# Graph network layers: edge-masked attention, relational mean convolution, and a gated output

A Trainium2 kernel in raw Bass, and a series of changes to it. Each change is traced through the code, then its result is given.

The sync engine streams 72 weight pieces into the slots of `raw`, four pieces per matrix in the order of `SEQUENCE`. The tensor engine multiplies the pieces into the PSUM accumulators `acc[0]` and `acc[1]` (two chunks of the last matrix into `side`), and uses `turn` and `side` for transposes, scores, counts and message sums. The vector and scalar engines evacuate PSUM, add biases, and compute the normalisations, softmax, means and gate, while the GpSimd engine builds constants, edge codes and masks. The engines are ordered against each other by explicit semaphores: `raw_landed` counts arrivals per slot, `piece_used` counts consumed pieces, `taken` counts evacuations, and named semaphores cover the remaining steps. At the end `outT` is transposed into PSUM, copied to `out_rows` and stored in three transfers that together raise `out_landed` to 48.

## The inputs

The reference program's inputs, by name, type and shape:

~~~text
x: float32 [96, 1024]
src: int32 [1632]
dst: int32 [1632]
edge_type_5: int32 [1632]
edge_type_8: int32 [1632]
L0_gnn_edge_type_weights: float32 [4]
L0_gnn_wq: float32 [1024, 1024]
L0_gnn_bq: float32 [1024]
L0_gnn_wk: float32 [1024, 1024]
L0_gnn_bk: float32 [1024]
L0_gnn_wv: float32 [1024, 1024]
L0_gnn_bv: float32 [1024]
L0_gnn_wiq: float32 [1024, 1024]
L0_gnn_biq: float32 [1024]
L0_gnn_wik: float32 [1024, 1024]
L0_gnn_bik: float32 [1024]
L0_gnn_wiv: float32 [1024, 1024]
L0_gnn_biv: float32 [1024]
L0_gnn_wo: float32 [1024, 1024]
L0_gnn_bo: float32 [1024]
L1_gnn_weight: float32 [8, 1024, 1024]
L1_gnn_root: float32 [1024, 1024]
L1_gnn_bias: float32 [1024]
L1_gnn_w_gate: float32 [2048, 1024]
L1_gnn_b_gate: float32 [1024]
~~~

## The kernel

This version passes the check below. Parts that the changes do not touch are left out, as marked.

~~~python
from contextlib import ExitStack
import numpy as np
import concourse.bass as bass
from concourse import mybir
F32 = mybir.dt.float32
F32R = mybir.dt.float32r
F16 = mybir.dt.float16
I32 = mybir.dt.int32
ALU = mybir.AluOpType
ACT = mybir.ActivationFunctionType
AX = mybir.AxisListType
P = 128
LN_EPS = 1e-5
NO_EDGE = -1e30
WQ, WK, WIQ, WIK, WV, WIV, WO, ROOT, REL0 = range(9)
RELATIONS = 8
WG_X, WG_U = REL0 + RELATIONS, REL0 + RELATIONS + 1
PIECES = 4
SEQUENCE = [WQ, WK, WIQ, WIK, WV, WIV, WO, ROOT, WG_X, *range(REL0, REL0 + RELATIONS), WG_U]
KINDS = [0, 2, 1, 3]
SLOTS = 6
B_Q, B_K, B_IQ, B_IK, B_V, B_IV, B_O, B_U, B_Z = range(9)
TAKEN = [WQ, WK, WIQ, WIK, WV, WIV, WO, REL0 + RELATIONS - 1]
def gnn_kernel(nc, x, weights, biases, edge_columns, edge_rows, type_weights, out):
    N, D = x.shape
    C = D // P
    HALF = D // 2
    CH = C // 2
    R = RELATIONS
    HEADS = 16
    HD = D // HEADS
    HH = HEADS // 2
    HQ = HH // 2
    EP = edge_columns.shape[0]
    EC = edge_columns.shape[1] // 4
    E = EP * EC
    BANK_CHUNKS = EC // 4
    SCALE = float(HD) ** -0.5
    N_PIECES = PIECES * len(SEQUENCE)
    TW = N * CH
    NB = biases.shape[0]
    assert D == 1024 and N % 32 == 0 and N <= P and EC == 16 and EP <= P
    assert weights.shape[0] == N_PIECES
    with ExitStack() as ctx:
        def sb(name, shape, dt=F32):
            return ctx.enter_context(nc.sbuf_tensor(name, shape, dt))
        def sem(name):
            return ctx.enter_context(nc.semaphore(name))
        raw = sb("raw", [P, SLOTS, CH * HALF])
        x_sb = sb("x_sb", [N, D])
        rows = sb("rows", [N, D])
        v2 = sb("v2", [P, D])
        out_rows = sb("out_rows", [N, D])
        hT = sb("hT", [P, C * N])
        qT = sb("qT", [P, C * N])
# ... lines 56 to 61 left out
        baseT = sb("baseT", [P, C * N])
        outT = sb("outT", [P, C * N])
        mean = sb("mean", [P, C, R * N])
        centredT, squareT, h2T = qT, q2T, kT
# ... lines 66 to 76 left out
        bias_cols = sb("bias_cols", [P, NB * C])
        ident = sb("ident", [P, P])
        ones = sb("ones", [P, P], F32R)
        pow_args = sb("pow_args", [N, 2])
# ... lines 81 to 107 left out
        acc = [ctx.enter_context(nc.psum_tensor(f"acc{i}", [P, 2, HALF], F32)) for i in range(2)]
        turn = ctx.enter_context(nc.psum_tensor("turn", [P, 2, HALF], F32))
        side = ctx.enter_context(nc.psum_tensor("side", [P, 2, HALF], F32))
# ... lines 111 to 116 left out
        out_landed = sem("out_landed")
        piece_used = sem("piece_used")
        consts_ready = sem("consts_ready")
        vec = sem("vec")
# ... lines 121 to 170 left out
        mixed = sem("mixed")
        mix_ready = sem("mix_ready")
        rows_turned = sem("rows_turned")
        chunks_summed = sem("chunks_summed")
        mean_shown = sem("mean_shown")
        centred = sem("centred")
        r_ready = sem("r_ready")
        squared = sem("squared")
        squares_summed = sem("squares_summed")
        var_shown = sem("var_shown")
        var_ready = sem("var_ready")
        x1_diag_ready = sem("x1_diag_ready")
        x1_scale_shown = sem("x1_scale_shown")
        h2_ready = sem("h2_ready")
        root_taken = sem("root_taken")
        msgs_high = sem("msgs_high")
        msgs_low = sem("msgs_low")
        sums_shown = sem("sums_shown")
        mean_ready = sem("mean_ready")
        tanh_ready = sem("tanh_ready")
        gate_ready = sem("gate_ready")
        z_taken = sem("z_taken")
        z_shown = sem("z_shown")
        out_made = sem("out_made")
        out_turned = sem("out_turned")
        out_ready = sem("out_ready")
        out_first = sem("out_first")
        out_last = sem("out_last")
        def edges(k):
            return edge_f[:, k * EC:(k + 1) * EC]
        src_f, dst_f, type5_f, type8_f = (edges(k) for k in range(4))
        tmp = [edge_tmp[:, k * EC:(k + 1) * EC] for k in range(6)]
        key_f, rel_key_f, code_e, base_f, dup_f, zero_f = tmp
        def first_piece(m):
            return PIECES * SEQUENCE.index(m)
        def done_at(m, b):
            return first_piece(m) + 3 + b
        def taken_at(m, b):
            return 2 * TAKEN.index(m) + b + 1
        def bank(t, b):
            return t[:, b, 0:TW]
        def half(t, b):
            return t[:, b * TW:(b + 1) * TW]
        def cols(t, b):
            return t[:, b * HALF:(b + 1) * HALF]
        def fourth(t, q):
            return t[:, q * D // 4:(q + 1) * D // 4]
        def h_turn(q):
            return (turn, acc[1])[q // 2][:, q % 2, 0:2 * N]
        def by_chunk(ap):
            return ap.rearrange("p (c n) -> p c n", n=N)
        def bias_of(m, b):
            at = m * C + b * CH
            return bias_cols[:, at:at + CH].rearrange("p (c a) -> p c a", a=1).to_broadcast([P, CH, N])
        block = ctx.enter_context(nc.Block())
        @block.sync
        def _(sp):
            def fetch(n):
                where = PIECES * SEQUENCE[n // PIECES] + KINDS[n % PIECES]
                if n >= SLOTS:
                    sp.wait_ge(piece_used, n - SLOTS + 1)
                sp.dma_start(raw[:, n % SLOTS, :], weights[where]).then_inc(raw_landed[n % SLOTS], 16)
            sp.dma_start(cols(x_sb, 0), cols(x, 0)).then_inc(x_landed[0], 16)
            for n in range(N_PIECES):
                fetch(n)
            sp.wait_ge(out_first, 2)
            sp.dma_start(cols(out, 0), cols(out_rows, 0)).then_inc(out_landed, 16)
            sp.wait_ge(out_last, 1)
            sp.dma_start(out[:, D - P:D], out_rows[:, D - P:D]).then_inc(out_landed, 16)
            sp.wait_ge(out_landed, 48)
        @block.gpsimd
        def _(gp):
            own = [0]
            def step(ins):
                own[0] += 1
                ins.then_inc(pool, 1)
                gp.wait_ge(pool, own[0])
            step(gp.memset(ident[:, :], 0.0))
            gp.affine_select(out=ident[:, :], in_=ident[:, :], compare_op=ALU.not_equal, fill=1.0, base=0,
                             pattern=[[-1, P]], channel_multiplier=1).then_inc(consts_ready, 1)
            gp.memset(ones[:, :].bitcast(F32), 1.0).then_inc(consts_ready, 1)
            gp.memset(ones_f[:, :], 1.0).then_inc(consts_ready, 1)
            gp.memset(inv_width[:, :], 1.0 / D).then_inc(consts_ready, 1)
            gp.memset(pow_args[:, 0:1], LN_EPS).then_inc(consts_ready, 1)
            gp.memset(pow_args[:, 1:2], -0.5).then_inc(consts_ready, 1)
            gp.iota(iota_i, [[1, R * N]], base=0, channel_multiplier=0).then_inc(iota_made, 1)
            gp.wait_ge(consts_ready, 6)
            def inverse_root():
                gp.tensor_tensor(moments[:, 3:4], moments[:, 2:3], pow_args[:, 1:2],
                                 ALU.pow).then_inc(scale_ready, 1)
            gp.wait_ge(moments_ready, 1)
            step(gp.tensor_tensor(moments[:, 2:3], moments[:, 1:2], pow_args[:, 0:1], ALU.add))
            inverse_root()
            step(gp.memset(key_mul[:, :], 1.0))
            gp.memset(key_mul[0:1, :], float(N)).then_inc(edges_ready, 1)
            gp.wait_ge(edges_landed, 16)
            step(gp.tensor_copy(edge_f[:, :], edge_i[:, :]))
            step(gp.tensor_scalar(zero_f, src_f, float(N), None, ALU.mult))
            gp.tensor_tensor(key_f, zero_f, dst_f, ALU.add).then_inc(edges_ready, 1)
            step(gp.tensor_scalar(dup_f, type8_f, float(N), None, ALU.mult))
            gp.tensor_tensor(rel_key_f, dup_f, dst_f, ALU.add).then_inc(edges_ready, 1)
            step(gp.tensor_scalar(zero_f, type5_f, 0.0, 4.0, ALU.is_equal, ALU.mult))
            step(gp.tensor_tensor(code_e, type5_f, zero_f, ALU.add))
            step(gp.iota(base_i[:, :], [[8, EC]], base=8, channel_multiplier=0))
            step(gp.tensor_copy(base_f, base_i[:, :]))
            step(gp.tensor_tensor(code_e, code_e, base_f, ALU.add))
            gp.wait_ge(keys_compared, 4)
            gp.affine_select(out=same_key[:, :, :], in_=same_key[:, :, :], compare_op=ALU.is_gt, fill=0.0,
                             base=0, pattern=[[0, EC], [1, EP]], channel_multiplier=-1).then_inc(same_masked, 1)
            gp.wait_ge(dup_found, 1)
            step(gp.tensor_scalar(zero_f, dup_f, 0.0, None, ALU.is_equal))
            gp.tensor_tensor(code_e, code_e, zero_f, ALU.mult).then_inc(code_ready, 1)
            gp.wait_ge(code_decoded, 1)
            gp.wait_ge(type_w_ready, 1)
            step(gp.tensor_scalar(code_m[:, 0, :], code_f[:, :], 0.0, 4.0, ALU.is_equal, ALU.mult))
            step(gp.tensor_tensor(code_m[:, 1, :], code_m[:, 0, :], ident[0:N, 0:N], ALU.mult))
            step(gp.tensor_tensor(code_m[:, 0, :], code_f[:, :], code_m[:, 1, :], ALU.add))
            gp.tensor_scalar(mask[:, :], code_m[:, 0, :], 0.0, NO_EDGE, ALU.is_equal, ALU.mult).then_inc(pool, 1)
            for k in range(4):
                gp.tensor_scalar(mask_t[:, k, :], code_m[:, 0, :], float(k + 1), tw[:, 12 + k:13 + k],
                                 ALU.is_equal, ALU.mult).then_inc(pool, 1)
            own[0] += 5
            gp.wait_ge(pool, own[0])
            for k in range(3):
                step(gp.tensor_tensor(mask[:, :], mask[:, :], mask_t[:, k, :], ALU.add))
            gp.tensor_tensor(mask[:, :], mask[:, :], mask_t[:, 3, :], ALU.add).then_inc(mask_ready, 1)
            gp.wait_ge(var_ready, 1)
            inverse_root()
        @block.scalar
        def _(act):
            act.dma_start(cols(x_sb, 1), cols(x, 1)).then_inc(x_landed[1], 16)
            act.dma_start(bias_rows[:, :], biases.rearrange("m (c p) -> (m c) p", p=P)).then_inc(bias_landed, 16)
            act.dma_start(row_i, edge_rows).then_inc(rows_landed, 16)
            act.dma_start(edge_i[:, :], edge_columns).then_inc(edges_landed, 16)
            act.dma_start(tw_in[:, :], type_weights.to_broadcast([N, 4])).then_inc(types_landed, 16)
            act.wait_ge(bias_turned, 1)
            act.activation(bias_cols[:, :], acc[1][:, 1, 0:NB * C], ACT.Copy).then_inc(bias_ready, 1)
            for q in range(4):
                act.wait_ge(h_turned, q + 1)
                act.activation(rT[:, 2 * q * N:2 * (q + 1) * N], h_turn(q), ACT.Copy).then_inc(h_ready, 1)
            act.wait_ge(rows_landed, 16)
            act.activation(row_h, row_i, ACT.Copy).then_inc(row_ready, 1)
            act.wait_ge(iota_made, 1)
            act.activation(node_iota[:, :], iota_i, ACT.Copy).then_inc(iota_ready, 1)
            act.wait_ge(types_landed, 16)
            act.activation(tw[:, 0:4], tw_in[:, :], ACT.Abs).then_inc(soft, 1)
# ... lines 317 to 321 left out
            def exponentials(h):
                act.wait_ge(shifted, h + 1)
                span = attn[:, h * HH * N:(h + 1) * HH * N]
                act.activation(span, span, ACT.Exp).then_inc(exp_ready, 1)
            def take_attn(h):
                act.wait_ge(attn_turned, h + 1)
                act.activation(attnT[:, h * HH * N:(h + 1) * HH * N].rearrange("p (b m) -> p b m", b=2),
                               (side, turn)[h][0:N, :, 0:HQ * N], ACT.Copy).then_inc(attn_taken, 1)
            def take_v2(b):
                act.wait_ge(v2_turned, b + 1)
                act.activation(cols(v2, b)[0:N, :], turn[0:N, b, :], ACT.Copy).then_inc(v2_ready, 1)
            def take_mix(b):
                act.wait_ge(mixed, b + 1)
                act.activation(half(hT, b), bank(turn, b), ACT.Copy).then_inc(mix_ready, 1)
            exponentials(0)
            exponentials(1)
            take_attn(0)
            take_attn(1)
            take_v2(0)
            take_v2(1)
            take_mix(0)
            take_mix(1)
            for b in range(2):
                act.wait_ge(centred, b + 1)
                act.activation(half(hT, b), half(centredT, b), ACT.Relu).then_inc(r_ready, 1)
            for b in range(2):
                act.activation(half(squareT, b), half(centredT, b), ACT.Square).then_inc(squared, 1)
            act.wait_ge(counted, EC)
            for b in range(2):
                act.activation(half(counts, b), side[0:N, b, 0:TW], ACT.Copy).then_inc(counts_taken, 1)
            act.wait_ge(totals_shown, 1)
            act.activation(per_count[:, :].rearrange("p (b n) -> p b n", b=2), side[:, :, 0:TW],
                           ACT.Copy).then_inc(totals_taken, 1)
            for b in range(2):
                act.wait_ge(rows_turned, b + 1)
                act.activation(cols(msgs[0], b), turn[0:N, b, :], ACT.Copy).then_inc(msgs_high, 1)
            for b in range(2):
                act.wait_ge(taken, taken_at(TAKEN[-1], b))
                act.activation(half(gateT, b), half(uT, b), ACT.Tanh).then_inc(tanh_ready, 1)
            act.wait_ge(out_turned, 1)
            act.activation(fourth(out_rows, 0), turn[0:N, 0, 0:D // 4], ACT.Copy).then_inc(out_first, 1)
            act.wait_ge(out_turned, 2)
            act.activation(out_rows[:, HALF:D - P], turn[0:N, 1, 0:3 * P], ACT.Copy).then_inc(out_ready, 1)
            act.wait_ge(out_ready, 1)
            act.dma_start(out[:, HALF:D - P], out_rows[:, HALF:D - P]).then_inc(out_landed, 16)
            act.wait_ge(out_landed, 48)
        @block.vector
        def _(dve):
            own = [0]
            def step(ins):
                own[0] += 1
                ins.then_inc(vec, 1)
                dve.wait_ge(vec, own[0])
            def take(m, b, dst, bias):
                dve.wait_ge(piece_used, done_at(m, b))
                a = acc[1 if SEQUENCE.index(m) % 2 or m >= ROOT else 0]
                dve.tensor_tensor(by_chunk(half(dst, b)), by_chunk(bank(a, b)), bias_of(bias, b),
                                  ALU.add).then_inc(taken, 1)
            def take_both(m, dst, bias):
                for b in range(2):
                    take(m, b, dst, bias)
            def aggregate():
                own[0] += 2
                dve.wait_ge(vec, own[0])
                return dve.bn_aggr(moments[:, 0:2], stats[:, :, :])
            for b in range(2):
                dve.wait_ge(x_landed[b], 16)
                dve.bn_stats(stats[:, b, :], cols(x_sb, b)).then_inc(vec, 1)
            aggregate().then_inc(moments_ready, 1)
            dve.wait_ge(moments_ready, 1)
            for q in range(4):
                dve.tensor_scalar(fourth(rows, q), fourth(x_sb, q), moments[:, 0:1], 0.0,
                                  ALU.subtract, ALU.max).then_inc(normed, 1)
            dve.wait_ge(scale_ready, 1)
            dve.tensor_scalar(scale_diag[:, :], ident[0:N, 0:N], moments[:, 3:4], None,
                              ALU.mult).then_inc(diag_ready, 1)
            dve.wait_ge(bias_ready, 1)
# ... lines 399 to 402 left out
            def compare_keys(r):
                dve.wait_ge(keys_shown, r + 1)
                if r == 0:
                    dve.wait_ge(edges_ready, 2)
                shown = (turn, side)[r]
                for b in range(2):
                    c = (2 * r + b) * BANK_CHUNKS
                    key = key_f[:, c:c + BANK_CHUNKS].rearrange("p (c a) -> p c a", a=1)
                    dve.tensor_tensor(same_key[:, c:c + BANK_CHUNKS, :],
                                      shown[0:EP, b, 0:BANK_CHUNKS * EP].rearrange("p (c e) -> p c e", e=EP),
                                      key.to_broadcast([EP, BANK_CHUNKS, EP]),
                                      ALU.is_equal).then_inc(keys_compared, 1)
            def one_hot(dst, node, done):
                dve.tensor_tensor(dst[:, :, :],
                                  node_iota[:, 0:N].rearrange("p (a n) -> p a n", a=1).to_broadcast([EP, EC, N]),
                                  node.rearrange("p (c a) -> p c a", a=1).to_broadcast([EP, EC, N]),
                                  ALU.is_equal).then_inc(done, 1)
# ... lines 420 to 423 left out
            dve.wait_ge(scale_taken, 1)
            scale_of_chunks = scale_all[:, :].rearrange("p (a n) -> p a n", a=1).to_broadcast([P, CH, N])
            dve.wait_ge(h_ready, 4)
            for b in range(2):
                dve.tensor_tensor(by_chunk(half(hT, b)), by_chunk(half(rT, b)), scale_of_chunks,
                                  ALU.mult).then_inc(h_scaled, 1)
            def take_scaled(m, b, dst, bias):
                dve.wait_ge(piece_used, done_at(m, b))
                step(dve.tensor_tensor(by_chunk(half(dst, b)), by_chunk(bank(acc[0], b)), scale_of_chunks, ALU.mult))
                dve.tensor_tensor(by_chunk(half(dst, b)), by_chunk(half(dst, b)), bias_of(bias, b),
                                  ALU.add).then_inc(taken, 1)
            dve.wait_ge(iota_ready, 1)
            one_hot(src_hot, src_f, src_hot_ready)
            one_hot(dst_hot, dst_f, dst_equal)
            take_scaled(WQ, 0, qT, B_Q)
            dve.wait_ge(same_masked, 1)
            dve.tensor_reduce(dup_f, same_key[:, :, :], AX.X, ALU.max).then_inc(dup_found, 1)
            take_scaled(WQ, 1, qT, B_Q)
            dve.wait_ge(code_ready, 1)
            dve.wait_ge(dst_equal, 1)
# ... lines 444 to 447 left out
            def take_codes(r):
                dve.wait_ge(codes_shown, r + 1)
                dve.tensor_reduce(code_m[:, r, :],
                                  (side, turn)[r][0:N, :, 0:TW].rearrange("p b (c d) -> p d b c", d=N), AX.XY,
                                  ALU.max).then_inc(codes_taken, 1)
            def rel_one_hot(c):
                dve.tensor_scalar(rel_hot[:, c, :], node_iota[:, :], rel_key_f[:, c:c + 1], None,
                                  ALU.is_equal).then_inc(rel_hot_ready, 1)
# ... lines 456 to 470 left out
            def head_rows(h):
                return attn[:, h * HH * N:(h + 1) * HH * N].rearrange("p (j m) -> p j m", m=N)
            def spread(t, h):
                return t[:, h * HH:(h + 1) * HH].rearrange("p (j a) -> p j a", a=1).to_broadcast([N, HH, N])
# ... lines 475 to 489 left out
            def divide_by_sums(h):
                dve.wait_ge(exp_ready, h + 1)
                span = slice(h * HH, (h + 1) * HH)
                step(dve.tensor_reduce(row_sum[:, span], head_rows(h), AX.X, ALU.add))
                dve.reciprocal(row_inv[:, span], row_sum[:, span]).then_inc(inv_ready, 1)
                dve.wait_ge(inv_ready, h + 1)
                dve.tensor_tensor(head_rows(h), head_rows(h), spread(row_inv, h), ALU.mult).then_inc(probs_ready, 1)
# ... lines 497 to 504 left out
            def sum_chunks(to, src, done):
                dve.tensor_reduce(chunk_sum[:, to, :], src.rearrange("p (c n) -> p n c", n=N), AX.X,
                                  ALU.add).then_inc(done, 1)
            sum_chunks(0, xT, vec)
            own[0] += 1
            for b in range(2):
                dve.wait_ge(piece_used, done_at(WO, b))
                if b == 0:
                    sum_chunks(1, bank(acc[0], b), vec)
# ... lines 514 to 519 left out
                dve.tensor_tensor(half(xT, b), bank(acc[0], b), half(xT, b), ALU.add).then_inc(taken, 1)
            dve.wait_ge(taken, taken_at(WO, 1))
            dve.wait_ge(mean_shown, 1)
            for b in range(2):
                dve.tensor_tensor(by_chunk(half(centredT, b)), by_chunk(half(xT, b)),
                                  turn[:, 0, 0:N].rearrange("p (a n) -> p a n", a=1).to_broadcast([P, CH, N]),
                                  ALU.subtract).then_inc(centred, 1)
            dve.wait_ge(squared, 2)
            sum_chunks(3, squareT, squares_summed)
            dve.wait_ge(var_shown, 1)
            dve.tensor_scalar(moments[:, 2:3], turn[0:N, 1, 0:1], LN_EPS, None, ALU.add).then_inc(var_ready, 1)
            dve.wait_ge(scale_ready, 2)
            dve.tensor_scalar(x1_diag[:, :], ident[0:N, 0:N], moments[:, 3:4], None,
                              ALU.mult).then_inc(x1_diag_ready, 1)
            dve.wait_ge(x1_scale_shown, 1)
            step(dve.tensor_copy(x1_scale[:, :], turn[:, 1, 0:N]))
            x1_scales = x1_scale[:, :].rearrange("p (a n) -> p a n", a=1).to_broadcast([P, CH, N])
            dve.wait_ge(r_ready, 2)
            for b in range(2):
# ... lines 539 to 542 left out
            def invert_counts(q):
                span = per_count[:, q * 2 * N:(q + 1) * 2 * N]
                dve.reciprocal(span, span).then_inc(per_count_ready, 1)
            def take_root(b):
                dve.wait_ge(piece_used, done_at(ROOT, b))
                step(dve.tensor_tensor(by_chunk(half(uT, b)), by_chunk(bank(acc[1], b)), x1_scales, ALU.mult))
                dve.tensor_tensor(by_chunk(half(uT, b)), by_chunk(half(uT, b)), bias_of(B_U, b),
                                  ALU.add).then_inc(root_taken, 1)
            invert_counts(0)
            for b in range(2):
                dve.wait_ge(msgs_high, b + 1)
                dve.tensor_tensor(cols(msgs[1], b), turn[0:N, b, :], cols(msgs[0], b).bitcast(F32),
                                  ALU.subtract).then_inc(msgs_low, 1)
            take_root(0)
# ... lines 557 to 561 left out
            def take_sums(c):
                dve.wait_ge(sums_shown, c + 1)
                for b in range(2):
                    dve.tensor_tensor(mean[:, c, b * TW:(b + 1) * TW], bank((turn, side)[c % 2], b),
                                      half(per_count, b), ALU.mult).then_inc(mean_ready, 1)
            for c in range(C):
                take_sums(c)
            for b in range(2):
                dve.wait_ge(piece_used, done_at(WG_X, b))
                dve.tensor_tensor(by_chunk(half(outT, b)), by_chunk(bank(acc[0], b)), bias_of(B_Z, b),
                                  ALU.add).then_inc(z_taken, 1)
            for b in range(2):
                dve.tensor_tensor(half(baseT, b), half(xT, b), half(h2T, b), ALU.add).then_inc(vec, 1)
            own[0] += 2
            dve.wait_ge(root_taken, 2)
            for b in range(2):
                dve.wait_ge(piece_used, done_at(TAKEN[-1], b))
                dve.tensor_tensor(half(uT, b), bank(acc[1], b), half(uT, b), ALU.add).then_inc(taken, 1)
            dve.wait_ge(z_taken, 2)
            for b in range(2):
                dve.wait_ge(tanh_ready, b + 1)
                step(dve.tensor_tensor(half(gateT, b), half(gateT, b), half(h2T, b), ALU.subtract))
                step(dve.tensor_tensor(half(outT, b), half(gateT, b), half(outT, b), ALU.mult))
                step(dve.tensor_tensor(half(baseT, b), half(baseT, b), half(outT, b), ALU.add))
            def make_out(z, first, chunks):
                span = slice(first * N, (first + chunks) * N)
                step(dve.tensor_tensor(outT[:, span], z, gateT[:, span], ALU.mult))
                dve.tensor_tensor(outT[:, span], outT[:, span], baseT[:, span], ALU.add).then_inc(out_made, 1)
            dve.wait_ge(piece_used, done_at(WG_U, 0))
            make_out(bank(acc[0], 0), 0, CH)
            dve.wait_ge(z_shown, 1)
            make_out(acc[0][:, 1, 0:2 * N], CH, 2)
            dve.wait_ge(z_shown, 2)
            make_out(side[:, 0, 0:N], CH + 2, 1)
            dve.wait_ge(z_shown, 3)
            make_out(side[:, 1, 0:N], CH + 3, 1)
            dve.wait_ge(out_turned, 1)
            dve.tensor_copy(fourth(out_rows, 1), acc[1][0:N, 1, 0:D // 4]).then_inc(out_first, 1)
            dve.wait_ge(out_turned, 3)
            dve.tensor_copy(out_rows[:, D - P:D], acc[1][0:N, 0, 0:P]).then_inc(out_last, 1)
        @block.tensor
        def _(pe):
            def piece(n, moving, a, opens=True, closes=True):
                s, kind = n % SLOTS, KINDS[n % PIECES]
                b, k0 = kind // 2, CH * (kind % 2)
                pe.wait_ge(raw_landed[s], 16 * (n // SLOTS + 1))
                for c in range(CH):
                    for k in range(CH):
                        for g in range(2):
                            at = k * HALF + c * P + g * HD
                            mm = pe.matmul(a[g * HD:(g + 1) * HD, b, c * N:(c + 1) * N], raw[:, s, at:at + HD],
                                           moving(k0 + k), start=opens and k0 == 0 and c == 0 and k == 0,
                                           stop=closes and k0 > 0 and c == CH - 1 and k == CH - 1)
                mm.then_inc(piece_used, 1)
            def of(t):
                return lambda k: t[:, k * N:(k + 1) * N]
            def turn_rows(dst, b, src, done):
                for c in range(CH):
                    t = pe.transpose(dst[:, b, c * N:(c + 1) * N],
                                     src[:, (b * CH + c) * P:(b * CH + c + 1) * P], ident[0:N, 0:N])
                t.then_inc(done, 1)
            def turn_columns(dst, b, src, done):
                for c in range(CH):
                    t = pe.transpose(dst[0:N, b, c * P:(c + 1) * P],
                                     src[:, (b * CH + c) * N:(b * CH + c + 1) * N], ident[:, :])
                t.then_inc(done, 1)
            def show_keys(r):
                if r == 0:
                    pe.wait_ge(edges_ready, 1)
                    pe.wait_ge(row_ready, 1)
                else:
                    pe.wait_ge(x_biased, 2)
                w = BANK_CHUNKS * EP
                for b in range(2):
                    mm = pe.matmul((turn, side)[r][0:EP, b, 0:w], key_mul[:, :],
                                   row_h[:, (2 * r + b) * w:(2 * r + b + 1) * w], start=True, stop=True)
                mm.then_inc(keys_shown, 1)
            def show_codes(r):
                if r == 0:
                    pe.wait_ge(keys_compared, 4)
                    pe.wait_ge(src_hot_ready, 1)
                    pe.wait_ge(dst_hot_ready, 1)
                for j in range(EC // 2):
                    c = r * EC // 2 + j
                    mm = pe.matmul((side, turn)[r][0:N, j // CH, (j % CH) * N:(j % CH + 1) * N], src_hot[:, c, :],
                                   dst_hot[:, c, :], start=True, stop=True)
                mm.then_inc(codes_shown, 1)
            def count(c):
                if c == 0:
                    pe.wait_ge(attn_taken, 1)
                    pe.wait_ge(rel_hot_ready, EC)
                for b in range(2):
                    mm = pe.matmul(side[0:N, b, 0:TW], src_hot[:, c, :], rel_hot[:, c, b * TW:(b + 1) * TW],
                                   start=c == 0, stop=c == EC - 1)
                mm.then_inc(counted, 1)
            def show_scores(h):
                pe.wait_ge(taken, taken_at(WIK, h))
                if h == 0:
                    pe.wait_ge(codes_taken, 2)
                for j in range(HQ):
                    for odd in range(2):
                        rows_ = slice(odd * HD, (odd + 1) * HD)
                        at = slice((h * HQ + j) * N, (h * HQ + j + 1) * N)
                        mm = pe.matmul((side, turn)[h][0:N, odd, j * N:(j + 1) * N], q2T[rows_, at], k2T[rows_, at],
                                       start=True, stop=True)
                mm.then_inc(scores_shown, 1)
            def turn_attn(h):
                pe.wait_ge(probs_ready, h + 1)
                for j in range(HH):
                    t = pe.transpose((side, turn)[h][0:N, j // HQ, (j % HQ) * N:(j % HQ + 1) * N],
                                     attn[:, (h * HH + j) * N:(h * HH + j + 1) * N], ident[0:N, 0:N])
                t.then_inc(attn_turned, 1)
            def turn_v2(b):
                pe.wait_ge(taken, taken_at(WIV, b))
                if b == 0:
                    pe.wait_ge(attn_taken, 2)
                turn_columns(turn, b, kT, v2_turned)
            def mix_values(h):
                pe.wait_ge(v2_ready, h + 1)
                for j in range(HQ):
                    for odd in range(2):
                        head = h * HH + 2 * j + odd
                        at = (h * HH + odd * HQ + j) * N
                        mm = pe.matmul(turn[odd * HD:(odd + 1) * HD, h, j * N:(j + 1) * N],
                                       v2[0:N, head * HD:(head + 1) * HD], attnT[:, at:at + N],
                                       start=True, stop=True)
                mm.then_inc(mixed, 1)
# ... lines 689 to 692 left out
            pe.wait_ge(bias_landed, 16)
            pe.transpose(acc[1][:, 1, 0:NB * C], bias_rows[:, :], ident[0:NB * C, 0:NB * C]).then_inc(bias_turned, 1)
            for q in range(4):
                pe.wait_ge(normed, q + 1)
# ... lines 697 to 720 left out
            n = first_piece(WIQ)
            pe.wait_ge(taken, taken_at(WQ, 0))
            piece(n, of(qT), acc[0])
            pe.wait_ge(taken, taken_at(WQ, 1))
            piece(n + 1, of(qT), acc[0])
            piece(n + 2, of(qT), acc[0])
            piece(n + 3, of(qT), acc[0])
            n = first_piece(WIK)
            pe.wait_ge(taken, taken_at(WK, 0))
            piece(n, of(kT), acc[1])
            pe.wait_ge(taken, taken_at(WK, 1))
            piece(n + 1, of(kT), acc[1])
            piece(n + 2, of(kT), acc[1])
            piece(n + 3, of(kT), acc[1])
            n = first_piece(WV)
            pe.wait_ge(taken, taken_at(WIQ, 1))
            piece(n, of(hT), acc[0])
            show_scores(0)
# ... lines 739 to 742 left out
            n = first_piece(WIV)
            pe.wait_ge(taken, taken_at(WV, 0))
            piece(n, of(qT), acc[1])
            piece(n + 1, of(qT), acc[1])
            turn_attn(0)
            turn_attn(1)
            pe.wait_ge(taken, taken_at(WV, 1))
            piece(n + 2, of(qT), acc[1])
            piece(n + 3, of(qT), acc[1])
# ... lines 752 to 766 left out
            def average(to, part, first, last):
                for g in range(2):
                    mm = pe.matmul(to[g * HD:(g + 1) * HD, :], inv_width[:, :], chunk_sum[:, part, :], start=first,
                                   stop=last)
                return mm
            pe.wait_ge(chunks_summed, 1)
            average(turn[:, 0, 0:N], 0, True, False)
            count(5)
            pe.wait_ge(chunks_summed, 2)
            average(turn[:, 0, 0:N], 2, False, True).then_inc(mean_shown, 1)
            for c in range(6, EC):
                count(c)
            def sum_messages(c):
# ... lines 780 to 786 left out
                for s in range(2):
                    for b in range(2):
                        mm = pe.matmul(bank((turn, side)[c % 2], b), msgs[s][:, c * P:(c + 1) * P], half(counts, b),
                                       start=s == 0, stop=s == 1)
                mm.then_inc(sums_shown, 1)
            n = first_piece(ROOT)
            pe.wait_ge(r_ready, 1)
            piece(n, of(hT), acc[1])
            pe.wait_ge(squares_summed, 1)
            pe.matmul(turn[0:N, 1, 0:1], chunk_sum[:, 3, :], inv_width[:, 0:1], start=True,
                      stop=True).then_inc(var_shown, 1)
            piece(n + 1, of(hT), acc[1])
            pe.wait_ge(x1_diag_ready, 1)
            pe.matmul(turn[:, 1, 0:N], ones_f[:, :], x1_diag[:, :], start=True, stop=True).then_inc(x1_scale_shown, 1)
            pe.wait_ge(counts_taken, 2)
            for b in range(2):
# ... lines 803 to 806 left out
            for b in range(2):
                pe.wait_ge(h2_ready, b + 1)
                turn_columns(turn, b, h2T, rows_turned)
            piece(n + 3, of(hT), acc[1])
            n = first_piece(WG_X)
# ... lines 812 to 815 left out
            def of_mean(r):
                return lambda k: mean[:, k, r * N:(r + 1) * N]
            for r in range(R):
                n = first_piece(REL0 + r)
# ... lines 820 to 823 left out
                        pe.wait_ge(mean_ready, C if j == 0 else 2 * C)
                    piece(n + j, of_mean(r), acc[1], opens=r == 0, closes=r == R - 1)
            def gate_piece(n):
                s, kind = n % SLOTS, KINDS[n % PIECES]
                b, k0 = kind // 2, CH * (kind % 2)
                pe.wait_ge(raw_landed[s], 16 * (n // SLOTS + 1))
                for c in range(CH):
                    alone = b == 1 and c >= 2
                    z = side[:, c - 2, 0:N] if alone else acc[0][:, b, c * N:(c + 1) * N]
                    for k in range(CH):
                        for g in range(2):
                            at = k * HALF + c * P + g * HD
                            mm = pe.matmul(z[g * HD:(g + 1) * HD, :], raw[:, s, at:at + HD], of(uT)(k0 + k),
                                           start=k0 == 0 and k == 0 and (c == 0 or alone),
                                           stop=k0 > 0 and k == CH - 1 and (alone or c == (CH - 1, 1)[b]))
                    if b == 1 and k0 > 0 and c > 0:
                        mm.then_inc(z_shown, 1)
                if not (b == 1 and k0 > 0):
                    mm.then_inc(piece_used, 1)
            n = first_piece(WG_U)
            for j in range(PIECES):
                if j % 2 == 0:
                    pe.wait_ge(taken, taken_at(TAKEN[-1], j // 2))
                if j < 2:
                    pe.wait_ge(z_taken, j + 1)
                gate_piece(n + j)
            pe.wait_ge(out_made, 1)
            for c in range(CH):
                t = pe.transpose((turn[0:N, 0, :], acc[1][0:N, 1, :])[c // 2][:, (c % 2) * P:(c % 2 + 1) * P],
                                 outT[:, c * N:(c + 1) * N], ident[:, :])
            t.then_inc(out_turned, 1)
            pe.wait_ge(out_made, 3)
            for c in range(3):
                t = pe.transpose(turn[0:N, 1, c * P:(c + 1) * P], outT[:, (CH + c) * N:(CH + c + 1) * N], ident[:, :])
            t.then_inc(out_turned, 1)
            pe.wait_ge(out_made, 4)
            pe.transpose(acc[1][0:N, 0, 0:P], outT[:, (C - 1) * N:C * N], ident[:, :]).then_inc(out_turned, 1)
def kernel(**inputs):
    import concourse.bacc as _bacc
    from concourse.bass_utils import run_bass_kernel_spmd as _run
    a = {k: np.asarray(v) for k, v in inputs.items()}
    gate = a["L1_gnn_w_gate"]
    D = gate.shape[1]
    mats = [a[f"L0_gnn_{n}"].T for n in ("wq", "wk", "wiq", "wik", "wv", "wiv", "wo")]
    mats += [a["L1_gnn_root"], *a["L1_gnn_weight"], gate[D:], gate[:D]]
    w = np.stack(mats).reshape(len(mats), 2, D // P // 2, P, 2, D // 2)
    w = w.transpose(0, 4, 1, 3, 2, 5).reshape(len(mats) * PIECES, P, -1)
    names = ["L0_gnn_bq", "L0_gnn_bk", "L0_gnn_biq", "L0_gnn_bik", "L0_gnn_bv", "L0_gnn_biv", "L0_gnn_bo",
             "L1_gnn_bias", "L1_gnn_b_gate"]
    E = a["src"].shape[0]
    chunks = 16
    edge_columns = np.concatenate([a[n].reshape(chunks, E // chunks).T
                                   for n in ("src", "dst", "edge_type_5", "edge_type_8")], axis=1)
    arrays = {
        "x": a["x"],
        "weights": w,
        "biases": np.stack([a[n] for n in names]),
        "edge_columns": edge_columns,
# ... lines 882 to 886 left out
    args = [nc.dram_tensor(k, v.shape, mybir.dt.from_np(v.dtype), kind="ExternalInput").ap()
            for k, v in arrays.items()]
    out = nc.dram_tensor("out", a["x"].shape, F32, kind="ExternalOutput").ap()
    gnn_kernel(nc, *args, out)
    r = _run(nc, [arrays], core_ids=[0])
    return r.results[0]["out"]
~~~

## The check

Each version is built for the chip and then run in the instruction-level simulator with its race detector on. The run must end, and the outputs must be finite and agree with the reference within bounds. A version can fail by a data race (a PSUM bank conflict among them), a semaphore race, a deadlock, NaN or inf, wrong values, a read of memory that it has not written, or a refusal by the build. The simulator fills memory that was never written with NaN and refuses most reads of bytes that still belong to an earlier tile.

## Change 1, to the kernel above

~~~diff
--- before.py
+++ after.py
@@ -233,9 +233,7 @@
             sp.dma_start(cols(x_sb, 0), cols(x, 0)).then_inc(x_landed[0], 16)
             for n in range(N_PIECES):
                 fetch(n)
-            sp.wait_ge(out_first, 2)
-            sp.dma_start(cols(out, 0), cols(out_rows, 0)).then_inc(out_landed, 16)
-            sp.wait_ge(out_last, 1)
+            sp.wait_ge(out_ready, 1)
             sp.dma_start(out[:, D - P:D], out_rows[:, D - P:D]).then_inc(out_landed, 16)
             sp.wait_ge(out_landed, 48)
         @block.gpsimd
@@ -359,10 +357,12 @@
                 act.wait_ge(taken, taken_at(TAKEN[-1], b))
                 act.activation(half(gateT, b), half(uT, b), ACT.Tanh).then_inc(tanh_ready, 1)
             act.wait_ge(out_turned, 1)
-            act.activation(fourth(out_rows, 0), turn[0:N, 0, 0:D // 4], ACT.Copy).then_inc(out_first, 1)
+            act.activation(cols(out_rows, 0), turn[0:N, 0, :], ACT.Copy).then_inc(out_first, 1)
+            act.wait_ge(out_first, 1)
+            act.dma_start(cols(out, 0), cols(out_rows, 0)).then_inc(out_landed, 16)
             act.wait_ge(out_turned, 2)
-            act.activation(out_rows[:, HALF:D - P], turn[0:N, 1, 0:3 * P], ACT.Copy).then_inc(out_ready, 1)
-            act.wait_ge(out_ready, 1)
+            act.activation(out_rows[:, HALF:D - P], turn[0:N, 1, 0:3 * P], ACT.Copy).then_inc(out_first, 1)
+            act.wait_ge(out_first, 2)
             act.dma_start(out[:, HALF:D - P], out_rows[:, HALF:D - P]).then_inc(out_landed, 16)
             act.wait_ge(out_landed, 48)
         @block.vector
@@ -595,10 +595,8 @@
             make_out(side[:, 0, 0:N], CH + 2, 1)
             dve.wait_ge(z_shown, 3)
             make_out(side[:, 1, 0:N], CH + 3, 1)
-            dve.wait_ge(out_turned, 1)
-            dve.tensor_copy(fourth(out_rows, 1), acc[1][0:N, 1, 0:D // 4]).then_inc(out_first, 1)
             dve.wait_ge(out_turned, 3)
-            dve.tensor_copy(out_rows[:, D - P:D], acc[1][0:N, 0, 0:P]).then_inc(out_last, 1)
+            dve.tensor_copy(out_rows[:, D - P:D], acc[1][0:N, 0, 0:P]).then_inc(out_ready, 1)
         @block.tensor
         def _(pe):
             def piece(n, moving, a, opens=True, closes=True):
@@ -848,10 +846,7 @@
                     pe.wait_ge(z_taken, j + 1)
                 gate_piece(n + j)
             pe.wait_ge(out_made, 1)
-            for c in range(CH):
-                t = pe.transpose((turn[0:N, 0, :], acc[1][0:N, 1, :])[c // 2][:, (c % 2) * P:(c % 2 + 1) * P],
-                                 outT[:, c * N:(c + 1) * N], ident[:, :])
-            t.then_inc(out_turned, 1)
+            turn_columns(turn, 0, outT, out_turned)
             pe.wait_ge(out_made, 3)
             for c in range(3):
                 t = pe.transpose(turn[0:N, 1, c * P:(c + 1) * P], outT[:, (CH + c) * N:(CH + c + 1) * N], ident[:, :])
~~~

The change transposes the first four chunks of `outT` into `turn` bank 0 alone, has the scalar engine copy and store that half, and reassigns `out_first` and `out_ready`. Two things are to be checked: whether each output store's wait covers the copy that fills its part of `out_rows`, and whether `turn_columns` writes every column of `turn[0:N, 0, :]` that the copy reads.

The scalar engine's first copy writes `cols(out_rows, 0)`, columns 0–511, and raises `out_first` to 1; `act.wait_ge(out_first, 1)` stands before the store of those columns. Its second copy writes `out_rows[:, HALF:D - P]`, columns 512–895, and raises the count to 2, which `act.wait_ge(out_first, 2)` awaits before that store. The vector engine fills columns 896–1023 and raises `out_ready`, which holds the sync engine's store. Each store therefore follows the copy of its own columns, and three stores give the 48 that both issuers await.

`turn_columns` runs c = 0..3 and writes `dst[0:N, b, c * P:(c + 1) * P]`: columns 0–127, 128–255, 256–383 and 384–511 of bank 0, all 512 that the copy reads. Its sources are chunks 0–3 of `outT`, finished when `out_made` reaches 1. The increment of `out_turned` rides on the fourth transpose, and the Trainium skill's TensorE page states that matmuls complete in program order. Later transposes go to `turn` bank 1 and `acc[1]` bank 0, away from that read.

Verdict: it passes the check.

Result: the version passed the check.

## Change 2, to the kernel above

This one passes the check and is taken as given; a later change starts from it.

~~~diff
--- before.py
+++ after.py
@@ -18,7 +18,10 @@
 PIECES = 4
 SEQUENCE = [WQ, WK, WIQ, WIK, WV, WIV, WO, ROOT, WG_X, *range(REL0, REL0 + RELATIONS), WG_U]
 KINDS = [0, 2, 1, 3]
-SLOTS = 6
+SLOTS = 12
+def pieces_ahead(n):
+    m = SEQUENCE[n // 4]
+    return {WQ: 4, WK: 4, WIQ: 5, WIK: 5, WV: 6, WIV: 7, WO: 8, ROOT: 10}.get(m, SLOTS)
 B_Q, B_K, B_IQ, B_IK, B_V, B_IV, B_O, B_U, B_Z = range(9)
 TAKEN = [WQ, WK, WIQ, WIK, WV, WIV, WO, REL0 + RELATIONS - 1]
 def gnn_kernel(nc, x, weights, biases, edge_columns, edge_rows, type_weights, out):
@@ -227,8 +230,9 @@
         def _(sp):
             def fetch(n):
                 where = PIECES * SEQUENCE[n // PIECES] + KINDS[n % PIECES]
-                if n >= SLOTS:
-                    sp.wait_ge(piece_used, n - SLOTS + 1)
+                ahead = pieces_ahead(n)
+                if n >= ahead:
+                    sp.wait_ge(piece_used, n - ahead + 1)
                 sp.dma_start(raw[:, n % SLOTS, :], weights[where]).then_inc(raw_landed[n % SLOTS], 16)
             sp.dma_start(cols(x_sb, 0), cols(x, 0)).then_inc(x_landed[0], 16)
             for n in range(N_PIECES):
~~~

## Change 3, on top of change 2

~~~diff
--- before.py
+++ after.py
@@ -230,9 +230,8 @@
         def _(sp):
             def fetch(n):
                 where = PIECES * SEQUENCE[n // PIECES] + KINDS[n % PIECES]
-                ahead = pieces_ahead(n)
-                if n >= ahead:
-                    sp.wait_ge(piece_used, n - ahead + 1)
+                if n >= SLOTS:
+                    sp.wait_ge(piece_used, n - SLOTS + 1)
                 sp.dma_start(raw[:, n % SLOTS, :], weights[where]).then_inc(raw_landed[n % SLOTS], 16)
             sp.dma_start(cols(x_sb, 0), cols(x, 0)).then_inc(x_landed[0], 16)
             for n in range(N_PIECES):
~~~

The change makes `fetch` wait by the fixed distance `SLOTS` instead of `pieces_ahead(n)`, so up to twelve pieces may be outstanding from the start. Two things are to be checked: whether `piece_used` reaching `n - SLOTS + 1` means that the previous piece in slot `n % SLOTS` has been read, and whether each `raw_landed` semaphore counts only one transfer in flight.

Pieces 0–11 go to twelve different slots with no wait. From n = 12 on, `fetch` awaits `piece_used` at n − 11 and then overwrites slot `n % 12`, whose previous tenant is piece n − 12. `piece` increments once, on its last matmul, and the Trainium skill's TensorE page states that matmuls complete in program order. A count of n − 11 therefore means pieces 0 through n − 12 are finished, and the old contents of the slot have been read. `fetch(12)` needs only piece 0, whose transfer is already issued, and `fetch(71)` needs 60 of the 71 increments.

Piece n − 12 itself starts after `pe.wait_ge(raw_landed[s], 16 * (n // SLOTS + 1))`, evaluated with its own index. That value is the full 16 for every transfer so far into the slot. Since `fetch(n)` follows that piece's completion, the semaphore stands at exactly 16 × (n // 12) when the new transfer begins. Only this one transfer can then add to it, so the next full multiple of 16 means the new bytes have landed.

Verdict: it passes the check.

Result: the version passed the check.

## Change 4, on top of change 1

~~~diff
--- before.py
+++ after.py
@@ -195,7 +195,6 @@
         out_turned = sem("out_turned")
         out_ready = sem("out_ready")
         out_first = sem("out_first")
-        out_last = sem("out_last")
         def edges(k):
             return edge_f[:, k * EC:(k + 1) * EC]
         src_f, dst_f, type5_f, type8_f = (edges(k) for k in range(4))
@@ -846,7 +845,10 @@
                     pe.wait_ge(z_taken, j + 1)
                 gate_piece(n + j)
             pe.wait_ge(out_made, 1)
-            turn_columns(turn, 0, outT, out_turned)
+            for c in range(CH):
+                t = pe.transpose((turn[0:N, 0, :], acc[1][0:N, 1, :])[c // 2][:, (c % 2) * P:(c % 2 + 1) * P],
+                                 outT[:, c * N:(c + 1) * N], ident[:, :])
+            t.then_inc(out_turned, 1)
             pe.wait_ge(out_made, 3)
             for c in range(3):
                 t = pe.transpose(turn[0:N, 1, c * P:(c + 1) * P], outT[:, (CH + c) * N:(CH + c + 1) * N], ident[:, :])
~~~

The change splits the transposes of the first four `outT` chunks between `turn` bank 0 and `acc[1]` bank 1, and removes the declaration of `out_last`. Two things are to be checked: whether no engine still names `out_last`, and whether the scalar copy into `cols(out_rows, 0)` reads the places where all four chunks are written.

In the version it starts from, the sync tail waits on `out_ready`, which the vector engine's last copy raises, and the scalar tail waits on `out_first` at 1 and 2, which its own copies raise. All three stores are gated by those two semaphores, so dropping the `out_last` declaration takes nothing from the tail.

The new loop selects its target with `c // 2`. Chunks 0 and 1 go to columns 0–255 of `turn[0:N, 0, :]`; chunks 2 and 3 go to columns 0–255 of `acc[1][0:N, 1, :]`. After `out_turned` reaches 1, the scalar engine still runs `act.activation(cols(out_rows, 0), turn[0:N, 0, :], ACT.Copy)`, which reads 512 columns of `turn` bank 0. Columns 256–511 there hold earlier finite data: the last printed writers are the message sums, last for c = 6, in columns 256–383, and the transposes of `h2T` in columns 384–511.

That old data lands in `out_rows` columns 256–511 and is stored. Chunks 2 and 3 stay in `acc[1]` bank 1, so a quarter of the output columns is wrong.

Verdict: it gives wrong values.

Result: the version gave wrong values.

~~~text
output 0 (96, 1024): relative error 4.883e-01 (under 2e-2 is asked for); farthest at (1, 473): 3.3797097206115723 for 19.257339477539062
~~~
